# A change to a kernel

A Trainium2 kernel in raw Bass. Each change is traced through the code before it is run; then its result is given, and at the end why.

## The inputs

The reference program's inputs, by name, type and shape:

~~~text
L0_attn_x: float32 [1, 4096, 256]
L0_attn_rms_w: float32 [256]
L0_attn_W_in: float32 [256, 1024]
L0_attn_conv_w: float32 [512, 1, 4]
L0_attn_conv_b: float32 [512]
L0_attn_W_x: float32 [512, 544]
L0_attn_W_dt: float32 [512, 512]
L0_attn_A_log: float32 [512, 16]
L0_attn_W_out: float32 [512, 256]
L0_ffn_w1: float32 [8, 256, 704]
L0_ffn_w3: float32 [8, 256, 704]
L0_ffn_w2: float32 [8, 704, 256]
~~~

## The kernel

This version passes the check below. Parts that the changes do not touch are left out, as marked.

~~~python
import concourse.bass as bass
from concourse import mybir
from contextlib import ExitStack
f32 = mybir.dt.float32
bf16 = mybir.dt.bfloat16
ALU = mybir.AluOpType
ACT = mybir.ActivationFunctionType
def mamba_moe_layer(nc, x, rms_w, W_in, conv_w, conv_b, W_x, W_dt, A_log, W_out, w1, w3, w2, out):
    T, D = x.shape[1], x.shape[2]
    DI, N = A_log.shape
    TAPS = conv_w.shape[2]
    E, _, FF = w1.shape
    P = 128
    TC = T // E
    NT = TC // P
    KD = D // P
    ND = DI // P
    HALO = TAPS - 1
    NG = 2
    GPD = N // NG
    Q = ND * GPD
    NS = Q * NG
    RING = 4
# ... lines 24 to 30 left out
    FT = FF // P
    FR = FF - FT * P
    W = 2 * N
    assert FR * 2 == P and Q % RING == 0 and Q % HC == 0 and TC == 512 and GPD * NG == N and N % SG == 0
    EPS = 1e-5
    ctx = ExitStack()
    with ctx:
        def sb(name, shape, dt=f32):
            return ctx.enter_context(nc.sbuf_tensor(name, shape, dt))
        def pb(name):
            return ctx.enter_context(nc.psum_tensor(name, [P, TC], f32))
        def sem(name):
# ... lines 43 to 45 left out
        ring = sb("ring", [P, RING, NG, TC])
        hc = sb("hc", [P, HC, NG, TC])
        dt_ = sb("dt_", [P, ND, TC])
        xs = sb("xs", [P, ND, TC])
        u = sb("u", [P, ND, TC])
        yt = sb("yt", [P, TC])
        sres_n = sb("sres_n", [P, ND, TC])
        sres = sb("sres", [P, ND, TC])
        xin = sb("xin", [P, NT, D])
        xT = sb("xT", [P, KD, TC])
        xpre = sb("xpre", [P, ND, HALO + TC])
        hb = sb("hb", [P, FT + 1, TC])
        x1 = sb("x1", [P, NT, D])
        xn2 = sb("xn2", [P, NT, D])
# ... lines 60 to 69 left out
        cw = sb("cw", [P, ND, TAPS])
        cb = sb("cb", [P, ND])
        rw = sb("rw", [P, KD])
        state = sb("state", [P, Q, NG])
        bn = sb("bn", [P, NT, 6])
# ... lines 75 to 91 stand in the diff
        ubank = pb("ubank")
        ybank = pb("ybank")
        ebank = [pb("ebank0"), pb("ebank1")]
# ... lines 95 to 116 stand in the diff
            return isinstance(i, int)
        def has_front(i):
            return not known(i) or i < E - 1
        def has_scan(i):
            return not known(i) or 0 <= i < E
        def has_back(i):
            return not known(i) or i >= 1
        def has_next(i):
            return not known(i) or i < E - 2
        def there(use, i):
# ... lines 127 to 141 stand in the diff
            return gbank[b]
        def wait_read(e, i, name, k):
# ... lines 144 to 159 stand in the diff
                self.sem, self.number = sem("s_" + name), number
                events.append(self)
            def wait(self, e, c, j=None):
                n = (c + 1) * self.number + (self.number if j is None else j)
                if not known(n) or n > self.number:
                    e.wait_ge(self.sem, n)
            def by(self, ins):
                ins.then_inc(self.sem, 1)
        x_in, x1_in, w13_in, w2_in, stored, win_in, wc_in, bc_out = (Event(n, k) for n, k in (
            ("x_in", 16), ("x1_in", 16), ("w13_in", 64), ("w2_in", 32), ("stored", 16), ("win_in", 16), ("wc_in", 16), ("bc_out", 16)))
        b_in = [Event(f"b_in{g}", 16) for g in range(N // SG)]
# ... lines 171 to 184 stand in the diff
        bud_ok = Event("bud_ok", len(DVE_BU))
        bup_ok = Event("bup_ok", len(POOL_BU))
        e_ok = Event("e_ok", NS)
        h_ok = Event("h_ok", NS)
        st_ok = Event("st_ok", Q // 2)
        ch_ok = Event("ch_ok", Q)
        y_ok = Event("y_ok", Q)
        yv_ok = Event("yv_ok", ND)
        x1a_ok = Event("x1a_ok", NT)
        bn2_ok = Event("bn2_ok", 1)
        stats2 = Event("stats2", 1)
# ... lines 196 to 202 stand in the diff
            if q in POOL_BU:
                bup_ok.wait(e, c, before(POOL_BU, q) + 1)
            else:
                bud_ok.wait(e, c, before(DVE_BU, q) + 1)
        def wait_all_bu(e, c, q):
            bup_ok.wait(e, c, before(POOL_BU, q))
            bud_ok.wait(e, c, before(DVE_BU, q))
        def tile_before(c, q, by):
            return (c, q - by) if q >= by else (c - 1, q - by + Q)
        s_ld = [sem(f"s_ld{n}") for n in range(5)]
        s_id = sem("s_id")
        s_c = sem("s_c")
        s_ca = sem("s_ca")
# ... lines 216 to 222 stand in the diff
            return t[0, bass.ds(c * TC, TC), :].rearrange("(b p) d -> p b d", p=P)
# ... lines 224 to 230 stand in the diff
                    if group and (always or has_scan(i)):
                        group(i, q)
                    for at, part, job in table:
                        if at == q and on[part][0]:
                            job(on[part][1], i)
# ... lines 236 to 245 left out
        def _(e):
            for ev in events:
                e.sem_inc(ev.sem, ev.number)
            for b in range(NB):
                e.sem_inc(full[b], lacking[b])
                e.sem_inc(free[b], lacking[b])
            def load_x(c):
                e.dma_start(xin[:, :, :], rows(x, c)).then_inc(x_in.sem, 16)
            def load_x1(c):
                e.dma_start(x1[:, :, :], rows(x, c)).then_inc(x1_in.sem, 16)
            def load_w13(c):
                for j, w in enumerate((w1, w3)):
                    src = w[bass.ds(c, 1), :, :].rearrange("a (k p) f -> p (a k) f", p=P)
                    e.dma_start(w13[:, :, j, :], src[:, :, 0:FT * P]).then_inc(w13_in.sem, 16)
                    e.dma_start(w13t[:, :, j * FR:(j + 1) * FR], src[:, :, FT * P:FF]).then_inc(w13_in.sem, 16)
            def load_w2(c):
                e.dma_start(w2s[:, 0:FT, :], w2[bass.ds(c, 1), 0:FT * P, :].rearrange("a (k p) d -> p (a k) d", p=P)).then_inc(w2_in.sem, 16)
                e.dma_start(w2s[P - FR:P, FT:FT + 1, :], w2[bass.ds(c, 1), FT * P:FF, :].rearrange("a p d -> p a d")).then_inc(w2_in.sem, 16)
            load_x(0)
            e.dma_start(cw[:, :, :], conv_w.rearrange("(d p) a k -> p d (a k)", p=P)).then_inc(s_ld[0], 16)
            e.dma_start(cb[:, :], conv_b.rearrange("(d p) -> p d", p=P), allow_slow_non_contiguous=True).then_inc(s_ld[0], 16)
            e.dma_start(rw[:, :], rms_w.rearrange("(d p) -> p d", p=P), allow_slow_non_contiguous=True).then_inc(s_ld[0], 16)
            e.dma_start(a_neg[:, :, :], A_log.rearrange("(d p) n -> p d n", p=P)).then_inc(s_ld[0], 16)
            e.dma_start(win[:, :, :], W_in.rearrange("(k p) n -> p k n", p=P)).then_inc(win_in.sem, 16)
# ... lines 270 to 275 left out
            def load_b(c, g):
                wait_all_bu(e, c - 1, Q - GPD + SQ * (g + 1))
                bc_out.wait(e, c)
                e.dma_start(b_all[:, SG * g:SG * (g + 1), :], bc_kept[SG * g:SG * (g + 1), :].unsqueeze(0).broadcast_to([P, SG, TC])
                            ).then_inc(b_in[g].sem, 16)
            def load_c(c, g):
                ch_ok.wait(e, c - 1, Q - GPD + SQ * (g + 1))
                e.dma_start(c_all[:, SG * g:SG * (g + 1), :], bc_kept[N + SG * g:N + SG * (g + 1), :].unsqueeze(0).broadcast_to([P, SG, TC])
                            ).then_inc(c_in[g].sem, 16)
            def iteration(i):
# ... lines 286 to 292 stand in the diff
                        wc_in.wait(e, 0)
                        e.dma_start(wc_kept[:, :], w_a[:, :]).then_inc(s_wk, 16)
                        e.wait_ge(s_wk, 32)
                    else:
                        wait_full(e, i, "RES", ND - 1)
                        e.dma_start(w_a[:, :], wc_kept[:, :]).then_inc(wc_in.sem, 16)
                    wait_read(e, i, "BC", 0)
                    for g in range(N // SG):
                        b_in[g].wait(e, i)
                        c_in[g].wait(e, i)
                    e.dma_start(bc_kept[:, :], bc_s[:, :]).then_inc(bc_out.sem, 16)
                if has_back(i) and (not known(i) or i < E):
                    wait_full(e, i, "UP", FT - 1)
# ... lines 306 to 327 stand in the diff
            e.wait_ge(s_c, KD)
            e.dma_start(win_kept[:, :], w_a[:, :]).then_inc(s_wk, 16)
            for i in range(-1, E + 1):
                iteration(i)
        @block.gpsimd
        def _(e):
            made = [0]
            def step(ins):
                made[0] += 1
                ins.then_inc(s_id, 1)
                e.wait_ge(s_id, made[0])
# ... lines 339 to 345 stand in the diff
            step(e.memset(st[:, :, :], 0.0))
# ... lines 347 to 354 stand in the diff
                x1a_ok.wait(e, c - 2)
# ... lines 356 to 387 stand in the diff
                return job
            def bu(c, q):
                d, n = q // GPD, q % GPD * NG
                u_ok.wait(e, c, d + 1)
                if d == 0:
                    b_in[n // SG].wait(e, c)
                cb, qb = tile_before(c, q, RING)
                ch_ok.wait(e, cb, qb + 1)
                st_ok.wait(e, cb, qb // 2 + 1)
                bup_ok.by(e.tensor_tensor(ring[:, q % RING, :, :], b_all[:, n:n + NG, :],
                                          u[:, d, :].unsqueeze(1).broadcast_to([P, NG, TC]), ALU.mult))
            def group(c, q):
                n = q % GPD * NG
                h_ok.wait(e, c, NG * (q + 1))
# ... lines 402 to 408 left out
                elif r >= Q and r - Q in POOL_BU and has_scan(c + 1):
                    bu(c + 1, r - Q)
            def first(c):
                for q in range(AHEAD):
# ... lines 413 to 429 stand in the diff
            def scale_weights():
                e.wait_ge(s_ld[0], 64)
                win_in.wait(e, 0)
                for k in range(KD):
                    e.tensor_scalar(win[:, k, :], win[:, k, :], rw[:, k:k + 1], None, ALU.mult).then_inc(s_c, 1)
                for d in range(ND):
                    for k in range(TAPS - 1):
                        e.tensor_scalar(cdiag[:, d, k, :], ident[:, :], cw[:, d, k:k + 1], None, ALU.mult).then_inc(s_c, 1)
            def weights_x(c, i):
# ... lines 439 to 443 left out
                wait_full(e, i, "RES", ND - 1)
                e.wait_ge(s_wk, 16)
                for k in range(ND):
                    e.wait_ge(s_tr, ND + k + 1)
                    e.tensor_copy(wc[:, k, :], spare[k][:, :]).then_inc(wc_in.sem, 16 // ND)
# ... lines 449 to 459 left out
            def x_stats(c, i):
                x_in.wait(e, c)
                stats.wait(e, c - 1)
                scales.wait(e, c - 1)
                row_stats(c, xin, bn, mv, bn_ok, stats)
# ... lines 465 to 471 stand in the diff
                    u_ok.wait(e, c - 1, d + 1)
                    bank = wait_full(e, i, "CV", d)
                    read_out(e.scalar_tensor_tensor(xs[:, d, :], xpre[:, d, HALO:HALO + TC], cw[:, d, HALO:TAPS], bank[:, :], ALU.mult, ALU.add),
                             "CV", d)
                return job
            def bu(c, q):
                d, n = q // GPD, q % GPD * NG
                ub_ok.wait(e, c, d + 1)
                if d == 0:
# ... lines 481 to 486 stand in the diff
                bu(c, 0)
            def group(c, q):
                wait_bu(e, c, q)
                st_ok.wait(e, c - 1, q // 2 + 1)
                for n in range(NG):
                    j = q * NG + n
                    e_ok.wait(e, c, j + 1)
                    row = ring[:, q % RING, n, :]
                    h_ok.by(e.tensor_tensor_scan(row, ebank[j % 2][:, :], row, initial=state[:, q, n:n + 1],
                                                 op0=ALU.mult, op1=ALU.add))
                if q + 1 < Q and q + 1 in DVE_BU:
# ... lines 498 to 506 stand in the diff
                    sr_ok.wait(e, c)
                    read_out(e.tensor_tensor(sres[:, d, :], bank[:, :], sres[:, d, :], ALU.mult), "YT", d)
                return job
            def add_rows(name, t, ready):
                def job(c, i):
                    bank = wait_full(e, i, name, t)
                    ready.wait(e, c)
                    two = x1[:, 2 * t:2 * t + 2, :]
                    read_out(e.tensor_tensor(two, two, bank[:, :].rearrange("p (b d) -> p b d", b=2), ALU.add), name, t)
                return job
            def x1_stats(c, i):
                for t in range(NT // 2):
                    wait_read(e, i, "M", t)
                stats2.wait(e, c - 1)
                scales2.wait(e, c - 1)
                row_stats(c, x1, bn2, mv2, bn2_ok, stats2)
            def hidden(f):
                def job(c, i):
                    silu_ok.wait(e, c, 2)
                    bank = wait_full(e, i, "UP", f)
                    read_out(e.tensor_tensor(hb[:, f, :], hb[:, f, :], bank[:, :], ALU.mult), "UP", f)
# ... lines 528 to 544 stand in the diff
            LOG_EXP = "natural_log_exp_and_others"
            e.preload_act_table_set(LOG_EXP)
            e.wait_ge(s_ld[0], 64)
            e.activation(a_neg[:, :, :], a_neg[:, :, :], ACT.Exp).then_inc(s_ca, 1)
            e.wait_ge(s_ca, 1)
            e.activation(a_neg[:, :, :], a_neg[:, :, :], ACT.Copy, scale=-1.0).then_inc(s_ca, 1)
            e.wait_ge(s_ca, 2)
# ... lines 552 to 563 stand in the diff
                    u_bank(c + 1, 0)
            def u_bank(c, d):
                u_ok.wait(e, c, d + 1)
                bud_ok.wait(e, c, before(DVE_BU, d * GPD))
                ub_ok.by(e.activation(ubank[:, :], u[:, d, :], ACT.Copy))
            def first(c):
                u_bank(c, 0)
            def move(name, k, i, dst, bias=None):
                bank = wait_full(e, i, name, k)
                if bias is None:
                    ins = e.activation(dst, bank[:, :], ACT.Copy)
                else:
                    ins = e.activation(dst, bank[:, :], ACT.Identity, bias=bias)
                read_out(ins, name, k)
            def normal(c, i):
# ... lines 579 to 585 stand in the diff
                        move(name, k, i, xT[:, k, :])
                return job
# ... lines 588 to 594 stand in the diff
                def job(c, i):
                    sr_ok.wait(e, c - 1)
# ... lines 597 to 609 stand in the diff
                bank = wait_full(e, i, "BC", 0)
                read_out(e.activation(bc_s[:, :], bank[0:W, :], ACT.Copy), "BC", 0)
            def y_read(d):
                def job(c, i):
                    y_ok.wait(e, c, GPD * (d + 1))
                    if d > 0:
                        wait_full(e, c, "YT", d - 1)
                    elif has_back(c):
# ... lines 618 to 641 stand in the diff
                for b in range(NT):
                    x1a_ok.by(e.activation(x1[:, b, :], x1[:, b, :], ACT.Identity,
                                           bias=kept[:, 1, 0, b:b + 1], scale=kept[:, 1, 1, b:b + 1]))
            def normal2(c, i):
                scales2.wait(e, c)
                for b in range(NT):
                    xn2_ok.by(e.activation(xn2[:, b, :], x1[:, b, :], ACT.Identity,
                                           bias=st2[:, 3, b:b + 1], scale=st2[:, 1, b:b + 1]))
            def gate(*fs):
                def job(c, i):
                    for f in fs:
                        move("GATE", f, i, hb[:, f, :])
                return job
# ... lines 655 to 680 stand in the diff
            def product(out_ap, terms):
                for n, (a, b) in enumerate(terms):
                    last = e.matmul(out_ap, a, b, start=(n == 0), stop=(n == len(terms) - 1))
                return last
            def cols(n):
                return slice(n * P, (n + 1) * P)
            e.wait_ge(s_id, POOL_CONSTS)
            e.wait_ge(s_c, DVE_CONSTS)
            def weights_x(c, i):
# ... lines 690 to 714 left out
            def y_turn(d):
                def job(c, i):
                    yv_ok.wait(e, c, d + 1)
                    bank = wait_free(e, i, "YT", d)
# ... lines 719 to 722 left out
            def turn(name, src, done):
                def job(c, i):
                    done.wait(e, c)
                    for k in range(KD):
                        bank = wait_free(e, i, name, k)
# ... lines 728 to 731 left out
            def project_in(name, d):
                def job(c, i):
                    if (name, d) == ("IN", 0):
                        win_in.wait(e, c)
                        for k in range(KD):
                            wait_read_before(e, i, "XT", k, ("IN", 0))
                    m = d + (ND if name == "RES" else 0)
                    bank = wait_free(e, i, name, d)
                    filled(product(bank[:, :], [(win[:, k, cols(m)], xT[:, k, :]) for k in range(KD)]), name, d)
                return job
            def convolve(d):
                def job(c, i):
                    wait_read_before(e, i, "IN", d, ("CV", d))
                    bank = wait_free(e, i, "CV", d)
                    filled(product(bank[:, :], [(cdiag[:, d, k, :], xpre[:, d, k:k + TC]) for k in range(TAPS - 1)]), "CV", d)
                return job
            def bc(c, i):
                xs_ok.wait(e, c)
                bank = wait_free(e, i, "BC", 0)
                filled(product(bank[0:W, :], [(wbc[:, k, :], xs[:, k, :]) for k in range(ND)]), "BC", 0)
            def dt_in(d):
                def job(c, i):
                    wc_in.wait(e, c)
                    bank = wait_free(e, i, "DT", d)
                    filled(product(bank[:, :], [(wc[:, k, cols(d)], xs[:, k, :]) for k in range(ND)]), "DT", d)
                return job
            def project(t):
                def job(c, i):
                    wait_read(e, i, "YT", ND - 1)
                    bank = wait_free(e, i, "M", t)
# ... lines 762 to 765 left out
            def expand(name, f):
                def job(c, i):
                    if (name, f) == ("GATE", 0):
                        w13_in.wait(e, c)
                        for k in range(KD):
                            wait_read_before(e, i, "OXT", k, ("GATE", 0))
                    bank = wait_free(e, i, name, f)
                    filled(product(bank[:, :], [(w13[:, k, int(name == "UP"), cols(f)], xT[:, k, :]) for k in range(KD)]), name, f)
                return job
            def tail(c, i):
                bank = wait_free(e, i, "TAIL", 0)
                filled(product(bank[:, :], [(w13t[:, k, :], xT[:, k, :]) for k in range(KD)]), "TAIL", 0)
# ... lines 778 to 784 stand in the diff
                    half(bank, 2 * t)
                return job
            def half(bank, b):
                tok = cols(b)
                return product(bank[:, b % 2 * D:(b % 2 + 1) * D], [(hb[:, f, tok], w2s[:, f, :]) for f in range(FT)]
                               + [(hb[FR:P, FT, tok], w2s[FR:P, FT, :])])
            def contract_on(t):
                def job(c, i):
                    filled(half(gbank[nth(i, "DOWN", t)[0]], 2 * t + 1), "DOWN", t)
                return job
            jobs = {"XT": lambda k: turn("XT", xin, xn_ok), "OXT": lambda k: turn("OXT", xn2, xn2_ok), "YT": y_turn,
# ... lines 796 to 803 stand in the diff
def kernel(**inputs):
    import numpy as _np
    import concourse.bacc as _bacc
    from concourse import mybir as _mybir
# ... lines 808 to 810 left out
    for name in _INS:
        a = _np.ascontiguousarray(inputs[name])
        arrays[f"in_{name}_dram"] = a
        args.append(nc.dram_tensor(f"in_{name}_dram", a.shape, _mybir.dt.from_np(a.dtype), kind="ExternalInput").ap())
    shape = inputs["L0_attn_x"].shape
    args.append(nc.dram_tensor("out_dram", shape, f32, kind="ExternalOutput").ap())
# ... lines 817 to 819 left out
~~~

## The check

Each version is built for the chip and then run in the instruction-level simulator with its race detector on. The run must end, and the outputs must be finite and agree with the reference within bounds. A version can fail by a data race, a semaphore race, a deadlock, NaN or inf, wrong values, a read of memory that it has not written, or a refusal by the build. The simulator fills memory that was never written with NaN and refuses most reads of bytes that still belong to an earlier tile.

## Change 1, to the kernel above

~~~diff
--- before.py
+++ after.py
@@ -75,17 +75,16 @@
         mv = sb("mv", [P, NT, 2])
         bn2 = sb("bn2", [P, NT, 6])
         mv2 = sb("mv2", [P, NT, 2])
-        st = sb("st", [P, 11, NT])
+        st = sb("st", [P, 8, NT])
         kept = sb("kept", [P, 2, 2, NT])
         st2 = sb("st2", [P, 4, NT])
-        consts = sb("consts", [P, 6, NT])
+        consts = sb("consts", [P, 5, NT])
         taken = sb("taken", [1, 1])
         win = w_a[:, :].rearrange("p (k n) -> p k n", k=KD)
         wc = w_a[:, :].rearrange("p (k n) -> p k n", k=ND)
         win_kept = nc.dram_tensor("win_kept", [P, KD * 2 * DI], f32, kind="Internal")
         wc_kept = nc.dram_tensor("wc_kept", [P, ND * DI], f32, kind="Internal")
         bc_kept = nc.dram_tensor("bc_kept", [W, TC], f32, kind="Internal")
-        up_t = xn2[:, NT // 2:NT, :].rearrange("p b d -> p (b d)")
         wx_ld = hb[:, :, :].rearrange("p a b -> p (a b)")[:, 0:ND * (DI + W)].rearrange("p (k n) -> p k n", k=ND)
         wxT = ring[:, :, :, :].rearrange("p r g t -> p (r g) t")[:, 0:ND, :]
         wdt_ld = ring[:, :, :, :].rearrange("p r g t -> p (r g) t")[:, ND:2 * ND, :]
@@ -95,22 +94,26 @@
         gbank = [pb(f"gbank{b}") for b in range(4)]
         NB = len(gbank)
         PLAN = [
-            (0, "front", "XT", 0), (0, "front", "IN", 0), (1, "front", "IN", 1), (2, "front", "IN", 2),
-            (3, "back", "YT", 3), (3, "front", "IN", 3), (4, "front", "CV", 0), (5, "back", "M", 0), (6, "back", "M", 1),
-            (7, "front", "CV", 1), (8, "front", "CV", 2), (9, "front", "RES", 0), (9, "front", "RES", 1),
-            (10, "front", "RES", 2), (10, "front", "RES", 3), (11, "scan", "YT", 0), (11, "front", "CV", 3), (12, "back", "OXT", 0),
-            (14, "back", "GATE", 0), (15, "back", "GATE", 1), (15, "back", "GATE", 2),
-            (16, "back", "GATE", 3), (17, "back", "GATE", 4), (17, "back", "TAIL", 0), (18, "front", "BC", 0),
-            (19, "scan", "YT", 1), (19, "front", "DT", 0), (20, "back", "UP", 0), (21, "back", "UP", 1),
-            (22, "back", "UP", 2), (22, "back", "UP", 3), (23, "back", "UP", 4), (24, "front", "DT", 1),
-            (25, "front", "DT", 2), (26, "front", "DT", 3), (27, "scan", "YT", 2), (27, "back", "DOWN", 0),
-            (29, "back", "DOWN", 1)]
+            (0, "front", "XT", 0, 1.2), (2, "front", "IN", 0, 3.1), (2, "front", "IN", 1, 3.3), (3, "front", "IN", 2, 4.1),
+            (3, "front", "IN", 3, 4.3), (4, "back", "YT", 3, 6.4), (5, "front", "CV", 0, 7.2), (6, "front", "CV", 1, 8.2),
+            (7, "back", "M", 0, 8.4), (8, "back", "M", 1, 9.3), (9, "front", "CV", 2, 10.2), (10, "front", "CV", 3, 11.2),
+            (12, "front", "RES", 0, 14.0), (12, "scan", "YT", 0, 15.3), (13, "front", "RES", 1, 14.1), (13, "front", "RES", 2, 15.0),
+            (14, "front", "RES", 3, 15.2), (14, "back", "OXT", 0, 15.4), (15, "front", "BC", 0, 17.2), (16, "back", "GATE", 0, 17.3),
+            (16, "back", "GATE", 1, 17.4), (17, "back", "GATE", 2, 18.2), (17, "back", "GATE", 3, 18.4), (18, "back", "GATE", 4, 19.2),
+            (18, "back", "TAIL", 0, 23.4), (19, "back", "UP", 0, 21.3), (20, "scan", "YT", 1, 21.4), (20, "back", "UP", 1, 22.2),
+            (21, "back", "UP", 2, 22.4), (21, "back", "UP", 3, 23.2), (22, "back", "UP", 4, 23.3), (22, "front", "DT", 0, 24.3),
+            (23, "front", "DT", 1, 26.2), (24, "front", "DT", 2, 28.2), (25, "back", "DOWN", 0, 28.4), (27, "back", "DOWN", 1, 30.2),
+            (28, "scan", "YT", 2, 30.3), (29, "front", "DT", 3, 32.3)]
         BANKS = {"XT": KD, "OXT": KD}
-        USES = [(name, k * BANKS.get(name, 1) + j) for _, _, name, k in PLAN for j in range(BANKS.get(name, 1))]
-        PART = {(name, k): part for _, part, name, k in PLAN}
-        assert len(USES) % NB == 0
-        PER = len(USES) // NB
-        POS = {use: p for p, use in enumerate(USES)}
+        USES = [(name, k * BANKS.get(name, 1) + j) for _, _, name, k, _ in PLAN for j in range(BANKS.get(name, 1))]
+        PART = {(name, k): part for _, part, name, k, _ in PLAN}
+        BANK, USED, out_at = {}, [[] for _ in range(NB)], [0.0] * NB
+        for at, _, name, k, until in PLAN:
+            for j in range(BANKS.get(name, 1)):
+                b = min(range(NB), key=lambda b: out_at[b])
+                use = (name, k * BANKS.get(name, 1) + j)
+                BANK[use], out_at[b] = b, until
+                USED[b].append(use)
         full = [sem(f"full{b}") for b in range(NB)]
         free = [sem(f"free{b}") for b in range(NB)]
         def known(i):
@@ -127,15 +130,16 @@
             name, k = use
             part = PART[name, k // BANKS.get(name, 1)]
             return {"scan": has_scan, "back": has_back, "front": has_front}[part](i)
-        def uses_of(b, i, before=len(USES)):
-            return sum(there(USES[p], i) for p in range(b, before, NB))
-        lacking = [2 * PER - uses_of(b, -1) - uses_of(b, 0) for b in range(NB)]
+        def uses_of(b, i, before=None):
+            uses = USED[b] if before is None else USED[b][:before]
+            return sum(there(use, i) for use in uses)
+        lacking = [2 * len(USED[b]) - uses_of(b, -1) - uses_of(b, 0) for b in range(NB)]
         def nth(i, name, k):
-            p = POS[name, k]
-            b = p % NB
+            b = BANK[name, k]
+            p = USED[b].index((name, k))
             if known(i):
                 return b, lacking[b] + sum(uses_of(b, j) for j in range(-1, i)) + uses_of(b, i, p) + 1
-            return b, (i + 1) * PER + p // NB + 1
+            return b, (i + 1) * len(USED[b]) + p + 1
         def wait_full(e, i, name, k):
             b, n = nth(i, name, k)
             e.wait_ge(full[b], n)
@@ -144,16 +148,18 @@
             b, n = nth(i, name, k)
             e.wait_ge(free[b], n)
         def wait_read_before(e, i, name, k, to):
-            if POS[name, k] % NB != POS[to] % NB:
+            if BANK[name, k] != BANK[to]:
                 wait_read(e, i, name, k)
         def wait_free(e, i, name, k):
             b, n = nth(i, name, k)
             e.wait_ge(free[b], n - 1)
             return gbank[b]
+        def wait_dt(e, c, d):
+            wait_read(e, c - 1, "DT", d)
         def filled(ins, name, k):
-            ins.then_inc(full[POS[name, k] % NB], 1)
+            ins.then_inc(full[BANK[name, k]], 1)
         def read_out(ins, name, k):
-            ins.then_inc(free[POS[name, k] % NB], 1)
+            ins.then_inc(free[BANK[name, k]], 1)
         events = []
         class Event:
             def __init__(self, name, number):
@@ -171,14 +177,12 @@
         c_in = [Event(f"c_in{g}", 16) for g in range(N // SG)]
         bn_ok = Event("bn_ok", 1)
         stats = Event("stats", 1)
-        scales = Event("scales", 11)
+        scales = Event("scales", 6)
         kept_ok = Event("kept_ok", 2)
         xn_ok = Event("xn_ok", NT)
         halo_ok = Event("halo_ok", 1)
         xs_ok = Event("xs_ok", ND)
-        rs_ok = Event("rs_ok", 1)
         soft = Event("soft", 3 * ND)
-        dt_ok = Event("dt_ok", ND)
         u_ok = Event("u_ok", ND)
         ub_ok = Event("ub_ok", ND)
         sr_ok = Event("sr_ok", 1)
@@ -196,7 +200,6 @@
         scales2 = Event("scales2", 4)
         xn2_ok = Event("xn2_ok", NT)
         silu_ok = Event("silu_ok", 3)
-        tail_ok = Event("tail_ok", 1)
         def before(tiles, q):
             return sum(t < q for t in tiles)
         def wait_bu(e, c, q):
@@ -216,7 +219,7 @@
         s_wk = sem("s_wk")
         s_tr = sem("s_tr")
         s_tc = sem("s_tc")
-        POOL_CONSTS, DVE_CONSTS = 13, KD + ND * (TAPS - 1)
+        POOL_CONSTS, DVE_CONSTS = 12, KD + ND * (TAPS - 1)
         spare = (ubank, ybank, *ebank)
         block = ctx.enter_context(nc.Block())
         def rows(t, c):
@@ -224,7 +227,7 @@
         def run(e, table, group=None, first=None, always=False):
             def iteration(i):
                 on = {"next": (has_next(i), i + 2), "handed": (not known(i) or i < E, i + 1), "front": (has_front(i), i + 1),
-                      "set-up": (known(i) and i == -1, 0), "scan": (has_scan(i), i), "back": (has_back(i), i - 1), "any": (has_front(i) or has_back(i), i)}
+                      "set-up": (known(i) and i == -1, 0), "scan": (has_scan(i), i), "back": (has_back(i), i - 1), "any": (has_front(i) or has_back(i), i + 1)}
                 if first and known(i) and i == 0:
                     first(i)
                 for q in range(Q):
@@ -286,7 +289,7 @@
                 if has_scan(i):
                     load_c(i, N // SG - 1)
                 if has_next(i):
-                    xs_ok.wait(e, i + 1)
+                    wait_full(e, i, "XT", KD - 1)
                     load_x(i + 2)
                 if has_front(i):
                     if known(i) and i == -1:
@@ -306,22 +309,24 @@
                     load_w13(i)
                 if has_front(i):
                     load_b(i + 1, 0)
+                    load_c(i + 1, 0)
                     load_b(i + 1, 1)
+                if has_back(i) and (not known(i) or i < E):
+                    wait_full(e, i, "DOWN", NT // 2 - 1)
+                    load_w2(i)
                 if has_next(i):
                     wait_full(e, i, "DT", ND - 1)
                     e.dma_start(w_a[:, :], win_kept[:, :]).then_inc(win_in.sem, 16)
                 if has_front(i):
-                    load_c(i + 1, 0)
                     load_b(i + 1, 2)
                     load_c(i + 1, 1)
+                if has_back(i):
+                    wait_read(e, i, "DOWN", NT // 2 - 1)
+                    e.dma_start(rows(out, i - 1), x1[:, :, :]).then_inc(stored.sem, 16)
+                if has_front(i):
                     load_b(i + 1, 3)
                     load_c(i + 1, 2)
                 if has_back(i):
-                    if not known(i) or i < E:
-                        wait_full(e, i, "DOWN", NT // 2 - 1)
-                        load_w2(i)
-                    wait_read(e, i, "DOWN", NT // 2 - 1)
-                    e.dma_start(rows(out, i - 1), x1[:, :, :]).then_inc(stored.sem, 16)
                     stored.wait(e, i - 1)
                     if not known(i) or i < E:
                         load_x1(i)
@@ -339,7 +344,7 @@
             step(e.memset(ident[:, :], 0.0))
             step(e.affine_select(out=ident[:, :], in_=ident[:, :], compare_op=ALU.not_equal, fill=1.0,
                                  base=0, pattern=[[-1, P]], channel_multiplier=1))
-            for n, value in enumerate((-0.5, EPS, -1.0, 1.0, 0.0, 0.0)):
+            for n, value in enumerate((-0.5, -0.5, 0.0, 0.0, -1.0)):
                 step(e.memset(consts[:, n, :], value))
             step(e.memset(state[:, :, :], 0.0))
             step(e.memset(xpre[:, :, 0:HALO], 0.0))
@@ -347,8 +352,7 @@
             step(e.memset(kept[:, :, :, :], 0.0))
             step(e.memset(taken[:, :], 0.0))
             assert made[0] == POOL_CONSTS
-            mhalf, eps, minus, one, zero = (consts[:, n, :] for n in range(5))
-            zeros = consts[:, 4:6, :]
+            mhalf, zeros, minus = consts[:, 0:2, :], consts[:, 2:4, :], consts[:, 4, :]
             def hand_on(c, i):
                 if not known(c) or c < E:
                     scales.wait(e, c)
@@ -356,32 +360,23 @@
                 kept_ok.by(e.tensor_tensor(kept[:, 1, :, :], kept[:, 0, :, :], zeros, ALU.add))
                 kept_ok.wait(e, c, 1)
                 if not known(c) or c < E:
-                    kept_ok.by(e.tensor_tensor(kept[:, 0, :, :], st[:, 9:11, :], zeros, ALU.add))
+                    kept_ok.by(e.tensor_tensor(kept[:, 0, :, :], st[:, 6:8, :], zeros, ALU.add))
             def front(c, i):
-                j = [0]
-                def then(ins):
-                    j[0] += 1
-                    scales.by(ins)
-                    scales.wait(e, c, j[0])
                 m, v = mv[:, :, 0], mv[:, :, 1]
-                ve, r, vr, ms, mse, r2, s, nm, bs, br, rp = (st[:, n, :] for n in range(11))
                 stats.wait(e, c)
                 xn_ok.wait(e, c - 1)
                 kept_ok.wait(e, c - 1)
-                then(e.tensor_tensor(ve, v, eps, ALU.add))
-                then(e.tensor_tensor(r, ve, mhalf, ALU.pow))
-                then(e.tensor_tensor(vr, v, r, ALU.mult))
-                then(e.tensor_tensor(ms, vr, r, ALU.mult))
-                then(e.tensor_tensor(mse, ms, eps, ALU.add))
-                then(e.tensor_tensor(r2, mse, mhalf, ALU.pow))
-                then(e.tensor_tensor(s, r, r2, ALU.mult))
-                then(e.tensor_tensor(nm, m, minus, ALU.mult))
-                then(e.tensor_tensor(bs, nm, s, ALU.mult))
-                then(e.tensor_tensor(br, nm, r, ALU.mult))
-                then(e.tensor_tensor(rp, r, one, ALU.add))
+                scales.by(e.tensor_tensor(st[:, 4, :], m, minus, ALU.mult))
+                scales.by(e.tensor_scalar(st[:, 0, :], v, 1.0 + EPS, EPS * EPS, ALU.mult, ALU.add))
+                scales.by(e.tensor_scalar(st[:, 1, :], v, 1.0, EPS, ALU.mult, ALU.add))
+                scales.wait(e, c, 3)
+                scales.by(e.tensor_tensor(st[:, 2:4, :], st[:, 0:2, :], mhalf, ALU.pow))
+                scales.wait(e, c, 4)
+                scales.by(e.tensor_tensor(st[:, 5:7, :], st[:, 2:4, :], st[:, 4, :].unsqueeze(1).broadcast_to([P, 2, NT]), ALU.mult))
+                scales.by(e.tensor_scalar(st[:, 7, :], st[:, 3, :], 1.0, 1.0, ALU.mult, ALU.add))
             def u_of(d):
                 def job(c, i):
-                    dt_ok.wait(e, c, d + 1)
+                    wait_dt(e, c, d)
                     xs_ok.wait(e, c)
                     ub_ok.wait(e, c - 1, d + 1)
                     u_ok.by(e.tensor_tensor(u[:, d, :], dt_[:, d, :], xs[:, d, :], ALU.mult))
@@ -413,17 +408,16 @@
                     if q in POOL_BU:
                         bu(c, q)
             def back(c, i):
-                def then(ins, j):
-                    scales2.by(ins)
-                    scales2.wait(e, c, j)
                 stats2.wait(e, c)
                 xn2_ok.wait(e, c - 1)
-                then(e.tensor_tensor(st2[:, 0, :], mv2[:, :, 1], eps, ALU.add), 1)
-                then(e.tensor_tensor(st2[:, 1, :], st2[:, 0, :], mhalf, ALU.pow), 2)
-                then(e.tensor_tensor(st2[:, 2, :], mv2[:, :, 0], minus, ALU.mult), 3)
-                then(e.tensor_tensor(st2[:, 3, :], st2[:, 2, :], st2[:, 1, :], ALU.mult), 4)
-            table = [(4, "scan", u_of(ND - 1)), (8, "back", back), (21, "handed", hand_on), (21, "next", front),
-                     (22, "front", u_of(0)), (26, "front", u_of(1)), (31, "front", u_of(2))]
+                scales2.by(e.tensor_tensor(st2[:, 2, :], mv2[:, :, 0], minus, ALU.mult))
+                scales2.by(e.tensor_scalar(st2[:, 0, :], mv2[:, :, 1], 1.0, EPS, ALU.mult, ALU.add))
+                scales2.wait(e, c, 2)
+                scales2.by(e.tensor_tensor(st2[:, 1, :], st2[:, 0, :], mhalf[:, 0, :], ALU.pow))
+                scales2.wait(e, c, 3)
+                scales2.by(e.tensor_tensor(st2[:, 3, :], st2[:, 2, :], st2[:, 1, :], ALU.mult))
+            table = [(0, "scan", u_of(ND - 1)), (9, "back", back), (14, "handed", hand_on), (15, "next", front),
+                     (24, "front", u_of(0)), (26, "front", u_of(1)), (28, "front", u_of(2))]
             run(e, table, group, first=first)
         @block.vector
         def _(e):
@@ -465,7 +459,10 @@
             def dt_of(d):
                 def job(c, i):
                     soft.wait(e, c, 3 * (d + 1))
-                    dt_ok.by(e.scalar_tensor_tensor(dt_[:, d, :], xpre[:, d, HALO:HALO + TC], 0.0, dt_[:, d, :], ALU.max, ALU.add))
+                    e_ok.wait(e, c - 1, GPD * NG * (d + 1))
+                    u_ok.wait(e, c - 1, d + 1)
+                    bank = wait_full(e, i, "DT", d)
+                    read_out(e.scalar_tensor_tensor(dt_[:, d, :], bank[:, :], 0.0, xpre[:, d, HALO:HALO + TC], ALU.max, ALU.add), "DT", d)
                 return job
             def convolved(d):
                 def job(c, i):
@@ -481,6 +478,7 @@
                     b_in[n // SG].wait(e, c)
                 cb, qb = tile_before(c, q, RING)
                 ch_ok.wait(e, cb, qb + 1)
+                st_ok.wait(e, cb, qb // 2 + 1)
                 bud_ok.by(e.tensor_tensor(ring[:, q % RING, :, :], b_all[:, n:n + NG, :],
                                           ubank[:, :].unsqueeze(1).broadcast_to([P, NG, TC]), ALU.mult))
             def first(c):
@@ -498,9 +496,6 @@
                     bu(c, q + 1)
                 elif q + 1 == Q and has_scan(c + 1):
                     bu(c + 1, 0)
-                if q % 2 == 1:
-                    h_ok.wait(e, c, NG * (q + 1))
-                    st_ok.by(e.tensor_copy(state[:, q - 1:q + 1, :], ring[:, (q - 1) % RING:(q - 1) % RING + 2, :, TC - 1]))
             def gated(d):
                 def job(c, i):
                     bank = wait_full(e, i, "YT", d)
@@ -528,17 +523,18 @@
                 return job
             def hidden_tail(c, i):
                 silu_ok.wait(e, c, 3)
-                wait_read(e, i, "TAIL", 0)
-                tail_ok.by(e.tensor_tensor(hb[FR:P, FT, :], hb[FR:P, FT, :], up_t[FR:P, :], ALU.mult))
+                bank = wait_full(e, i, "TAIL", 0)
+                read_out(e.tensor_tensor(hb[FR:P, FT, :], hb[FR:P, FT, :], bank[FR:P, :], ALU.mult), "TAIL", 0)
             e.wait_ge(s_id, POOL_CONSTS)
             table = [(0, "set-up", lambda c, i: scale_weights()), (14, "set-up", weights_x),
-                     (3, "scan", dt_of(ND - 1)), (4, "back", gated(ND - 1)), (5, "front", convolved(0)),
-                     (6, "back", add_rows("M", 0, x1a_ok)), (7, "back", add_rows("M", 1, x1a_ok)), (7, "back", x1_stats),
-                     (8, "front", convolved(1)), (9, "front", convolved(2)), (12, "front", convolved(3)),
-                     (12, "scan", gated(0)), (17, "next", x_stats), (20, "scan", gated(1)), (20, "back", hidden_tail),
-                     (21, "back", hidden(0)), (21, "front", dt_of(0)), (22, "back", hidden(1)), (23, "back", hidden(2)),
-                     (23, "back", hidden(3)), (24, "back", hidden(4)), (26, "front", dt_of(1)), (28, "scan", gated(2)),
-                     (28, "back", add_rows("DOWN", 0, xn2_ok)), (30, "front", dt_of(2)), (31, "back", add_rows("DOWN", 1, xn2_ok))]
+                     (5, "back", gated(ND - 1)), (6, "front", convolved(0)), (7, "front", convolved(1)),
+                     (7, "back", add_rows("M", 0, x1a_ok)), (8, "back", add_rows("M", 1, x1a_ok)), (8, "back", x1_stats),
+                     (9, "front", convolved(2)), (10, "front", convolved(3)), (13, "next", x_stats),
+                     (14, "scan", gated(0)), (20, "scan", gated(1)), (20, "back", hidden(0)),
+                     (21, "back", hidden(1)), (21, "back", hidden(2)), (22, "back", hidden(3)), (22, "back", hidden(4)),
+                     (22, "back", hidden_tail), (24, "front", dt_of(0)), (25, "front", dt_of(1)), (27, "front", dt_of(2)),
+                     (27, "back", add_rows("DOWN", 0, xn2_ok)), (29, "back", add_rows("DOWN", 1, xn2_ok)), (29, "scan", gated(2)),
+                     (31, "front", dt_of(ND - 1))]
             run(e, table, group, first=first)
         @block.scalar
         def _(e):
@@ -552,12 +548,16 @@
             e.wait_ge(s_id, POOL_CONSTS)
             def group(c, q):
                 d = q // GPD
-                dt_ok.wait(e, c, d + 1)
+                wait_dt(e, c, d)
                 for n in range(NG):
                     j = q * NG + n
                     h_ok.wait(e, c, j - 1)
                     k = q % GPD * NG + n
                     e_ok.by(e.activation(ebank[j % 2][:, :], dt_[:, d, :], ACT.Exp, scale=a_neg[:, d, k:k + 1]))
+                if q % 2 == 0 and (q > 0 or not known(c) or c > 0):
+                    cs, qs = tile_before(c, q, 2)
+                    h_ok.wait(e, cs, NG * (qs + 2))
+                    st_ok.by(e.activation(state[:, qs:qs + 2, :], ring[:, qs % RING:qs % RING + 2, :, TC - 1], ACT.Copy))
                 if q + 1 < Q and (q + 1) % GPD == 0:
                     u_bank(c, d + 1)
                 elif q + 1 == Q and has_scan(c + 1):
@@ -579,7 +579,7 @@
                 scales.wait(e, c)
                 for b in range(NT):
                     xn_ok.by(e.activation(xin[:, b, :], xin[:, b, :], ACT.Identity,
-                                          bias=st[:, 8, b:b + 1], scale=st[:, 6, b:b + 1]))
+                                          bias=st[:, 5, b:b + 1], scale=st[:, 2, b:b + 1]))
             def turned(name):
                 def job(c, i):
                     for k in range(KD):
@@ -588,7 +588,8 @@
             def before_conv(*ds):
                 def job(c, i):
                     for d in ds:
-                        dt_ok.wait(e, c - 1, d + 1)
+                        if not known(c) or c > 0:
+                            wait_dt(e, c - 1, d)
                         move("IN", d, i, xpre[:, d, HALO:HALO + TC])
                 return job
             def res(*ds):
@@ -597,13 +598,22 @@
                     for d in ds:
                         move("RES", d, i, sres_n[:, d, :])
                 return job
-            def front_silus(c, i):
-                wait_read(e, i, "CV", ND - 1)
-                halo_ok.by(e.activation(xpre[:, :, 0:HALO], xpre[:, :, TC:TC + HALO], ACT.Copy))
+            def silus(c, i):
+                if not (has_front(i) or has_scan(i)):
+                    return
+                if has_front(i):
+                    wait_read(e, i, "CV", ND - 1)
+                    halo_ok.by(e.activation(xpre[:, :, 0:HALO], xpre[:, :, TC:TC + HALO], ACT.Copy))
                 e.preload_act_table(ACT.Silu)
-                halo_ok.wait(e, c)
-                for d in range(ND):
-                    xs_ok.by(e.activation(xs[:, d, :], xs[:, d, :], ACT.Silu, bias=cb[:, d:d + 1]))
+                if has_front(i):
+                    halo_ok.wait(e, c)
+                    for d in range(ND):
+                        xs_ok.by(e.activation(xs[:, d, :], xs[:, d, :], ACT.Silu, bias=cb[:, d:d + 1]))
+                if has_scan(i):
+                    wait_read(e, i - 1, "RES", ND - 1)
+                    if has_back(i):
+                        wait_full(e, i, "M", NT // 2 - 1)
+                    sr_ok.by(e.activation(sres[:, :, :], sres_n[:, :, :], ACT.Silu))
                 e.preload_act_table_set(LOG_EXP)
             def bc_read(c, i):
                 bc_out.wait(e, c - 1)
@@ -618,24 +628,15 @@
                         wait_full(e, c, "YT", ND - 1)
                     yv_ok.by(e.activation(yt[:, :], ybank[:, :], ACT.Copy))
                 return job
-            def dt_raw(d):
-                return lambda c, i: move("DT", d, i, xpre[:, d, HALO:HALO + TC])
             def softplus(d):
                 def job(c, i):
-                    e_ok.wait(e, c - 1, GPD * NG * (d + 1))
-                    u_ok.wait(e, c - 1, d + 1)
-                    wait_read(e, i if d < ND - 1 else i - 1, "DT", d)
-                    soft.by(e.activation(dt_[:, d, :], xpre[:, d, HALO:HALO + TC], ACT.Abs))
+                    raw, part = wait_full(e, i, "DT", d), xpre[:, d, HALO:HALO + TC]
+                    soft.by(e.activation(part, raw[:, :], ACT.Abs))
                     soft.wait(e, c, 3 * d + 1)
-                    soft.by(e.activation(dt_[:, d, :], dt_[:, d, :], ACT.Exp, scale=-1.0))
+                    soft.by(e.activation(part, part, ACT.Exp, scale=-1.0))
                     soft.wait(e, c, 3 * d + 2)
-                    soft.by(e.activation(dt_[:, d, :], dt_[:, d, :], ACT.Ln, bias=1.0))
-                return job
-            def res_on(c, i):
-                rs_ok.wait(e, c)
-                if has_back(i):
-                    wait_full(e, i, "M", NT // 2 - 1)
-                sr_ok.by(e.activation(sres[:, :, :], sres_n[:, :, :], ACT.Copy))
+                    soft.by(e.activation(part, part, ACT.Ln, bias=1.0))
+                return job
             def residual(c, i):
                 x1_in.wait(e, c)
                 kept_ok.wait(e, c + 1, 1)
@@ -655,26 +656,20 @@
             def tails(c, i):
                 bank = wait_full(e, i, "TAIL", 0)
                 silu_ok.by(e.activation(hb[FR:P, FT, :], bank[0:FR, :], ACT.Copy))
-                read_out(e.activation(up_t[FR:P, :], bank[FR:P, :], ACT.Copy), "TAIL", 0)
-            def silus(c, i):
+            def gate_silus(c, i):
                 e.preload_act_table(ACT.Silu)
-                if has_back(i):
-                    wait_read(e, i, "TAIL", 0)
-                    silu_ok.by(e.activation(hb[:, 0:FT, :], hb[:, 0:FT, :], ACT.Silu))
-                    silu_ok.by(e.activation(hb[FR:P, FT, :], hb[FR:P, FT, :], ACT.Silu))
-                if has_front(i):
-                    wait_read(e, i, "RES", ND - 1)
-                    rs_ok.by(e.activation(sres_n[:, :, :], sres_n[:, :, :], ACT.Silu))
+                wait_read(e, i, "GATE", FT - 1)
+                silu_ok.by(e.activation(hb[:, 0:FT, :], hb[:, 0:FT, :], ACT.Silu))
+                silu_ok.wait(e, c, 1)
+                silu_ok.by(e.activation(hb[FR:P, FT, :], hb[FR:P, FT, :], ACT.Silu))
                 e.preload_act_table_set(LOG_EXP)
-            table = [(0, "front", turned("XT")), (1, "scan", softplus(ND - 1)), (1, "front", before_conv(0)),
-                     (2, "front", before_conv(1)), (2, "back", y_read(ND - 1)), (3, "front", before_conv(2)),
-                     (5, "front", before_conv(3)), (5, "back", residual), (8, "scan", res_on), (8, "back", normal2),
-                     (9, "front", res(0, 1)), (10, "front", res(2, 3)), (10, "scan", y_read(0)), (12, "back", turned("OXT")),
-                     (13, "front", front_silus), (15, "back", gate(0, 1)),
-                     (16, "back", gate(2, 3)), (17, "back", gate(4)), (17, "back", tails), (18, "any", silus),
-                     (18, "scan", y_read(1)), (19, "front", bc_read), (20, "front", dt_raw(0)), (20, "front", softplus(0)),
-                     (25, "front", dt_raw(1)), (25, "front", softplus(1)), (25, "next", normal), (26, "front", dt_raw(2)),
-                     (26, "scan", y_read(2)), (27, "front", dt_raw(3)), (29, "front", softplus(2))]
+            table = [(1, "front", turned("XT")), (3, "back", y_read(ND - 1)), (3, "front", before_conv(0, 1)),
+                     (4, "front", before_conv(2, 3)), (6, "back", residual), (11, "scan", y_read(0)), (12, "back", normal2),
+                     (13, "any", silus), (14, "front", res(0, 1)), (15, "back", turned("OXT")), (15, "front", res(2, 3)),
+                     (17, "front", bc_read), (17, "back", gate(0, 1)), (18, "back", gate(2, 3)), (19, "scan", y_read(1)),
+                     (19, "back", gate(4)), (19, "back", tails), (20, "back", gate_silus), (23, "front", softplus(0)),
+                     (25, "front", softplus(1)), (26, "next", normal), (27, "scan", y_read(2)), (27, "front", softplus(2)),
+                     (30, "front", softplus(ND - 1))]
             run(e, table, group, first=first)
         @block.tensor
         def _(e):
@@ -778,7 +773,7 @@
             def contract(t):
                 def job(c, i):
                     w2_in.wait(e, c)
-                    tail_ok.wait(e, c)
+                    wait_read(e, i, "TAIL", 0)
                     if t == 0:
                         wait_read_before(e, i, "UP", FT - 1, ("DOWN", 0))
                     bank = wait_free(e, i, "DOWN", t)
@@ -796,8 +791,8 @@
                     "IN": lambda d: project_in("IN", d), "RES": lambda d: project_in("RES", d), "M": project, "CV": convolve,
                     "GATE": lambda f: expand("GATE", f), "UP": lambda f: expand("UP", f), "TAIL": lambda k: tail,
                     "BC": lambda k: bc, "DT": dt_in, "DOWN": contract}
-            table = [(at, part, jobs[name](k)) for at, part, name, k in PLAN]
-            table += [(14, "set-up", weights_x), (28, "back", contract_on(0)), (30, "back", contract_on(1))]
+            table = [(at, part, jobs[name](k)) for at, part, name, k, _ in PLAN]
+            table += [(14, "set-up", weights_x), (26, "back", contract_on(0)), (28, "back", contract_on(1))]
             run(e, table, group, always=True)
 _INS = ["L0_attn_x", "L0_attn_rms_w", "L0_attn_W_in", "L0_attn_conv_w", "L0_attn_conv_b", "L0_attn_W_x", "L0_attn_W_dt",
         "L0_attn_A_log", "L0_attn_W_out", "L0_ffn_w1", "L0_ffn_w3", "L0_ffn_w2"]
~~~

### Trace

1. Inventory in diff order.
 - `st` becomes 8 rows, `consts` 5 rows, and `up_t` is gone.
 - PLAN gains end times. BANK/USED replace position modulo NB, and `lacking`, `nth`, `filled` and `read_out` follow.
 - `wait_dt` replaces `dt_ok`; `rs_ok` and `tail_ok` go; `scales` is 6; POOL_CONSTS is 12; "any" passes i+1.
 - Sync: `load_x` waits for XT full; `load_c`, `load_w2` and the store move.
 - Pool: new constants, new `front`/`back` arithmetic, new slots.
 - Vector: `dt_of` reads the DT bank and xpre; `bu` gains an `st_ok` wait; the state copy leaves; `hidden_tail` reads PSUM.
 - Scalar: state copy added; one `silus` for xs and sres; softplus in xpre; `gate_silus`.
 - Tensor: `contract` waits for the TAIL read; `contract_on` at 26 and 28.

2. Bank table, with KD=2, ND=4, FT=5, GPD=8, Q=32. Greedy choice by hand:
 - b0: XT0, IN2, CV1, CV3, RES2, OXT1, GATE1, TAIL, DOWN0.
 - b1: XT1, IN3, M0, RES0, RES3, BC, GATE3, YT1, UP3, DT1, YT2.
 - b2: IN0, YT3, M1, YT0, GATE0, GATE4, UP1, UP4, DT2, DT3.
 - b3: IN1, CV0, CV2, RES1, OXT0, GATE2, UP0, UP2, DT0, DOWN1.

 Each list follows PLAN order, which is the Tensor issue order within a slot, so `n - 1` always names the preceding fill. Is any reader of a predecessor placed behind the new fill? IN0 follows DT3 (Vector slot 31, previous trip). RES3 at 14 follows RES0, read at Scalar 14. DOWN0 at 25 follows TAIL, read at Vector 22. DOWN1 at 27 follows DT0, read at Vector 24. YT2 at 28 follows DT1, read at 25. DT3 at 29 follows DT2, read at 27. None is circular.

3. Counts with absent uses. For known i, `nth` adds real uses from -1 upward to `lacking`. Trip 1 starts at 2*len for each bank, equal to the other formula. The `before` index p is a position in USED[b] and slices the same list. Sync raises both semaphores by `lacking[b]`, so the trip at -1 starts correctly.

4. Constants. Pool steps are ident two, consts five, state, xpre, st, kept, taken: 12. Rows 0:2 are -0.5, rows 2:4 zero, row 4 -1. All are written before use.

5. `front` arithmetic. The old s was 1/sqrt((v+e)(v/(v+e)+e)) = 1/sqrt(v(1+e)+e²), exactly row 0 to the -0.5. Rows 2,3 are s and r; rows 5,6 are -m·s and -m·r; row 7 is r+1. `kept` takes 6:8, `normal` uses 5 and 2. Increments are 3+1+2=6. Waits 3 and 4 cover both reads after writes. `back` issues four, with waits at 2 and 3, and Scalar still reads rows 3 and 1.

6. State copy. Scalar at even q writes pair q-2, q-1. At q=4 it waits h_ok 8, so both tiles are scanned. At q=0, c=1 it takes (0,30) and h_ok 64. At c=0, q=0 it is skipped. Can a ring slot be overwritten first? Tile 4 reuses slot 0 and both `bu` now hold `st_ok.wait(e, cb, qb // 2 + 1)`; the scan still has `st_ok.wait(e, c - 1, q // 2 + 1)`. The last pair of the last chunk is never copied, and no later tile waits for it. The shape is [P,2,NG] on both sides.

7. Does that wait close a cycle? Vector `bu(c,6)` is issued after scan 5 and needs Scalar group 4, which needs scans up to 3. Vector `bu(c+1,0)` needs st_ok 15, given in Scalar group 30. Pool tile 3 of the next chunk needs Scalar group (c+1,0), which needs scans of tile 31 and no later Pool work. AHEAD is in lines not shown. Even at 4, Pool after ch q (q even) needs Scalar jobs through q+1. Those need Tensor slots at most q: OXT/RES3 14 for 15, GATE1 16 for 17, GATE4/TAIL 18 for 19, DT0 22 for 23. It remains acyclic.

8. Softplus. Scalar writes Abs, Exp, Ln to xpre with waits between. Vector waits `soft` 3(d+1), reads DT and xpre, and only then frees the bank, so the two engines never touch that bank together. The Trainium skill (PSUM page) makes even a read-read overlap a collision; `soft.wait` closes it. Only one input is PSUM. dt_ overwrites are held by `e_ok` and `u_ok` of c-1, moved to Vector. xpre reuse by `before_conv` waits for `wait_dt(e, c - 1, d)`, whose inner i-1 is the trip where that DT ran. The xpre halo copy and CV reads precede through `halo_ok` and the CV 3 read.

9. sres. At i, slot 13, Silu reads sres_n of chunk i after RES of i-1 was read, and waits for M 1 before overwriting sres. `res` at 14 waits `sr_ok` of i. `gated(0)` at 14 follows. At i=-1 only xs runs; at i=E-1 only sres; at E it returns. Since c is now i+1, `halo_ok.wait(e, c)` names the front chunk.

10. Tail. `tails` copies the lower half and increments silu_ok; `gate_silus` gives 2, waits 1, gives 3. `hidden_tail` waits 3 before touching TAIL, so Scalar's read is over. `contract` waits for that read, and the UP4 wait stands because b2 differs from b0. Both gate silus read earlier Scalar writes that are waited for: GATE 4 read, silu_ok 1.

11. xT is shared. RES3 is listed before OXT in slot 14, and OXT's fill must complete before Scalar writes xT. The skill's Tensor page says matmuls complete in program order, so the RES reads are over. GATE0 waits for both OXT banks. XT of the next trip comes after UP4, TAIL.

12. Sync. `load_x` after XT 1 full: both transposes of xin have finished in order, and the earlier in-place normal precedes them. x_stats at 13 needs this load, which comes before the RES and BC waits. `load_w2` waits for DOWN 1, finished at Tensor 28. b_in[0] and b_in[1] come before that wait, so Pool's lookahead is not behind it. The win reload waits for DT3; IN0 needs it next trip.

13. y reads move to 11, 19, 27 and 3. Tensor's y group is left out. If it lags two tiles, q=8 at slot 10 waits for Scalar 11, which needs only scans of tile 10; Vector issues those before `convolved(3)`. With a lag of one, slot 9 would hold CV2 and Vector 9, a cycle. The printed lines do not settle the lag. At 3 and 27, y_read is listed ahead of the other Scalar jobs of its slot; at 19 it is ahead of `gate(4)` and `tails`.

14. Set-up at i=-1: RES3 is listed before the appended `weights_x` at 14, and Vector's wait for RES ND-1 is met. BC follows at 15.

15. Weighing: no printed line yields a race or a wrong value. The riskiest new access is the Scalar state copy out of ring, closed by the new `st_ok.wait(e, cb, qb // 2 + 1)` in `bu`. The remaining risk is a deadlock through the unseen y lag. The forecast is a pass.

Verdict before the run: it passes the check (chance of passing: 82 in 100).

### Result

The version deadlocked.

~~~text
DeadlockException: Deadlock detected!
simulate(): machine quiescent with 16 timeline(s) still parked — deadlock:
  Core 0: PE waits for ACT, ACT waits for PE.
  The program has branches, so an instruction said to be still to come may never run.
  Core 0: PE is stuck at I-5841 (Matmult, kernel.py:724): free0 (Sem104) is 22 and must be >= 23. ACT I-3850 (Activation, kernel.py:574) adds 1 on each pass of its loop, and ACT is stuck in that loop at I-4120; 25 more instructions would add to it.
  Core 0: ACT is stuck at I-4120 (Activation, kernel.py:574): full0 (Sem100) is 23 and must be >= 24. PE I-5549 (Matmult, kernel.py:724) adds 1 on each pass of its loop, and PE is stuck in that loop at 
~~~

## Trying a fix

On the PE line, `free0` is 22 and must reach 23; on the ACT line, `full0` is 23 and must reach 24. The message is cut after that. Bank 0 holds XT0, IN2, CV1, CV3, RES2, OXT1 and so on, nine uses a trip. In trip 1, `nth` gives RES2 number 2*9+4+1 = 23 and OXT1 number 24. So PE holds OXT1's fill until RES2 is read, while ACT waits for OXT1. Change 1's Scalar table lists `turned("OXT")` before `res(2, 3)` in slot 15, so RES2's read stands behind that wait. Step 2 passed over this pair. The repair must issue the read first, as PLAN's end times 15.0 and 15.4 assume; swapping the entries keeps the bank plan. The other printed bank successors show no such inversion.

~~~diff
--- before.py
+++ after.py
@@ -666,5 +666,5 @@
             table = [(1, "front", turned("XT")), (3, "back", y_read(ND - 1)), (3, "front", before_conv(0, 1)),
                      (4, "front", before_conv(2, 3)), (6, "back", residual), (11, "scan", y_read(0)), (12, "back", normal2),
-                     (13, "any", silus), (14, "front", res(0, 1)), (15, "back", turned("OXT")), (15, "front", res(2, 3)),
+                     (13, "any", silus), (14, "front", res(0, 1)), (15, "front", res(2, 3)), (15, "back", turned("OXT")),
                      (17, "front", bc_read), (17, "back", gate(0, 1)), (18, "back", gate(2, 3)), (19, "scan", y_read(1)),
                      (19, "back", gate(4)), (19, "back", tails), (20, "back", gate_silus), (23, "front", softplus(0)),
~~~

RES2 and RES3 are filled before OXT in Tensor order, so `res(2, 3)` can run without OXT; its reads then free bank 0 for OXT1, and `turned("OXT")` follows. No semaphore count or allocation changes, and the xT writes still wait for OXT's fills. The risk is a second fault later in the trip, hidden until now: the left-out y group or a race in the new state copy. The other bank chains look acyclic, so a pass is likely. Chance of passing: 85 in 100.

The patched version passed the check.

The run confirms that the swap cures the deadlock: the check passes, though the patched version was not run on a chip. It gives up no part of the change; Scalar's OXT moves into `xT` now stand behind the reads of RES 2 and RES 3. Of "its reads then free bank 0", only the RES 2 read frees that bank, since RES 3 is on b1.

## Why change 1 failed

Each engine issues one in-order stream, and `run` issues the jobs of a slot in table order, so a wait on a later fill must not precede the read that frees its bank. The rule comes from the code. Before the change, `res(2, 3)` stood at slot 10 and `turned("OXT")` at 12. Trips -1 and 0 have no back part, so trip 1 is the first to meet the pair. The same waits would hang a chip; that was not run.

The trace in hindsight. Step 2 went wrong. It wrote b0 correctly with "RES2, OXT1" side by side, then tested only chosen pairs (IN0, RES3, DOWN0, DOWN1, YT2, DT3) and concluded "None is circular". The pair RES2 to OXT1 was never compared with the order of the reads on Scalar.

Step 7 repeated the gap: "OXT/RES3 14 for 15" compares Tensor slots with Scalar slots but not the order inside Scalar's slot 15. Step 11 treated the order of RES3 and OXT on Tensor only, for the sharing of `xT`, and did not ask in which order Scalar reads the banks. Step 13 raised the y lag, and step 15 was wrong to name it as the one remaining deadlock risk: the cycle stood in printed lines. The patched version leaves the y entries alone and passes, so that worry did not materialise in the simulator.

To carry over. When a change reassigns PSUM banks or reorders job tables, check every adjacent pair of uses of each bank, the pair across two trips too. The reader of the earlier use must be issued before anything on that engine waits for the later fill, ties within a slot included, and it must not depend on that fill through another engine.
